# Quantised cross-attention with residual, normalisation and a centroid-gated feed-forward layer

A Trainium2 kernel in raw Bass, and a series of changes to it. Each change is traced through the code, then its result is given.

The kernel normalises 16 row tiles of `x`, quantises them to eight bits and transposes them. It then multiplies them by 32 quantised context tiles, 16 for each of two batches, and adds the product to the transposed input held in `XY`. The sync queue loads inputs and stores results, the gpsimd queue spills `y` to DRAM, the vector and scalar engines share normalising, quantising and dequantising, and the tensor engine accumulates in eight PSUM banks. Batch 0 is centred, squared and scaled while batch 1 is still in attention, and a feed-forward stage with split-precision weights and row masks follows. All order between engines comes from explicit semaphore counts, with the `x`, `xT` and spill transfers alternating between two semaphores by parity.

## The inputs

The reference program's inputs, by name, type and shape:

~~~text
x: float32 [2, 1024, 2048]
ctx_4096: float32 [2, 2048, 2048]
L0_xattn_x1_scale: float32 [1]
L0_xattn_x1_zp: float32 [1]
L0_xattn_x2_scale: float32 [1]
L0_xattn_x2_zp: float32 [1]
L0_ffn_weight: float32 [2048, 2048]
L0_ffn_bias: float32 [2048]
L0_ffn_centroids: float32 [64, 2048]
L0_ffn_assignments: int32 [2048]
~~~

## The kernel

This version passes the check below. Parts that the changes do not touch are left out, as marked.

~~~python
from contextlib import ExitStack
import concourse.bass as bass
from concourse import mybir
ALU = mybir.AluOpType
ACT = mybir.ActivationFunctionType
AX = mybir.AxisListType
F32 = mybir.dt.float32
F16 = mybir.dt.float16
BF16 = mybir.dt.bfloat16
U8 = mybir.dt.uint8
I32 = mybir.dt.int32
P = 128
EPS = 1e-5
TEMPERATURE = 0.1
THRESHOLD = 0.01
ROUND = 1.5 * 2.0 ** 23
ZMAX = 1792.0
XN_SCALE = 1024.0
SPLIT_TOP = 2.0 ** 14
def bass_xattn_ffn(nc, x, xT, ctx_t, params, w_t, cent_t, bias_t, assign_b, out_t):
    M, D = x.shape
    B, NT, HALVES, _, KH, _ = ctx_t.shape
    NK = HALVES * KH
    MB = M // B
    C = cent_t.shape[2]
    G = 512
    MT = MB // P
    OT = w_t.shape[0]
    GB, GA = MB // G, M // G
    T_ALL = B * NT
    assert B == 2 and NK * P == D and NT * P == D and OT == NT and MT == 8 and GB == 2
    y_dram = nc.dram_tensor("y_spill", (NT, P, M), F32, kind="Internal").ap()
    with ExitStack() as ctx:
        def sb(name, shape, dt):
            return ctx.enter_context(nc.sbuf_tensor(name, shape, dt))
        def sem(name):
            return ctx.enter_context(nc.semaphore(name))
        XY = sb("XY", [P, NT, M], F32)
        XYh = XY[:, :, :].rearrange("p n m -> p (n m)").bitcast(F16).rearrange("p (n m) -> p n m", n=NT)
        R0 = sb("R0", [P, 2 * NK * MB], U8)
        RX = sb("RX", [P, 2 * D * 4], U8)
        xu8 = sb("xu8", [P, D], U8)
        xq = sb("xq", [P, D], F16)
        RC = sb("RC", [P, 2, KH * P * 4], U8)
        cu8 = sb("cu8", [P, 2, KH * P], U8)
        RQ = sb("RQ", [P, 2 * NK * P * 2], U8)
# ... lines 47 to 68 left out
        XR = 4
        def xs(t):
            return XY[:, bass.ds(2 * (t % XR), 2), MB:2 * MB]
        def xs_part(t, c):
            return XY[:, 2 * (t % XR) + c // 2, MB + (c % 2) * G:MB + (c % 2) * G + G]
        def q1T(b, k):
            if b == 1:
                return q1T1[:, k, :]
            n, h = NT // 2 + k // 2, k % 2
            return XYh[:, n, 2 * MB + h * MB:2 * MB + (h + 1) * MB]
# ... lines 79 to 104 left out
        ps = [ctx.enter_context(nc.psum_tensor(f"ps{i}", [P, G], F32)) for i in range(8)]
        ps_t = [ps[4 + h][:, :].bitcast(F16).rearrange("p (k m) -> p k m", m=P) for h in range(2)]
        (x_in0, x_in1, c_in0, c_in1, par_in, xt_in0, xt_in1, misc_in, asg_in, cent_in, w_in0, w_in1, y_in0, y_in1,
         spilled0, spilled1, stored0, stored1) = [sem(n) for n in (
            "x_in0 x_in1 c_in0 c_in1 par_in xt_in0 xt_in1 misc_in asg_in cent_in w_in0 w_in1 y_in0 y_in1 "
            "spilled0 spilled1 stored0 stored1").split()]
        x_in, c_in, w_in, y_in, stored = [x_in0, x_in1], [c_in0, c_in1], [w_in0, w_in1], [y_in0, y_in1], [stored0, stored1]
        xt_in, spilled = [xt_in0, xt_in1], [spilled0, spilled1]
        consts, const_step, const_ready = [sem(n) for n in "consts const_step const_ready".split()]
        stat_step, var_ready, root_ready, rstd_step, norm_ready, u8_ready, xq_ready, tp_ready, q1_ready = [
            sem(n) for n in "stat_step var_ready root_ready rstd_step norm_ready u8_ready xq_ready tp_ready q1_ready".split()]
        cu8_ready, q2_ready, attn_ready, y_ready, acc_ready = [
            sem(n) for n in "cu8_ready q2_ready attn_ready y_ready acc_ready".split()]
        (mean_ready, mu_ready, xc_ready, sq_ready, accv_ready, varp_ready, vt_ready, vroot_ready, r_step, xn_ready, hi_ready,
         lo_ready) = [sem(n) for n in (
            "mean_ready mu_ready xc_ready sq_ready accv_ready varp_ready vt_ready vroot_ready r_step xn_ready "
            "hi_ready lo_ready").split()]
        wmax_ready, wall_ready, wscale_step, wscale_ready, whi_ready, wlo_ready = [
            sem(n) for n in "wmax_ready wall_ready wscale_step wscale_ready whi_ready wlo_ready".split()]
        cmax_ready, call_ready, cscale_step, chi_ready, clo_ready = [
            sem(n) for n in "cmax_ready call_ready cscale_step chi_ready clo_ready".split()]
        (logit_ready, soft_step, shift_ready, exp_ready, hits_ready, count_ready, csel_ready, rows_ready, rsel_ready,
         diag_ready, qb_ready, qbc_ready, onehot_step) = [sem(n) for n in (
            "logit_ready soft_step shift_ready exp_ready hits_ready count_ready csel_ready rows_ready rsel_ready "
            "diag_ready qb_ready qbc_ready onehot_step").split()]
        waited = sem("waited")
        dense_ready, masked_ready, final_step, osc_ready = [
            sem(n) for n in "dense_ready masked_ready final_step osc_ready".split()]
        banks = [[0, 1, 4, 5], [2, 3, 6, 7]]
        def place(o, g):
            if isinstance(o, int) and o < 2:
                return 1 + 2 * o + g if g < GB else 3 + 2 * o + g
            return GA * o + g + 1
        INV_S1, INV_S2, S12, NZI1, NZI2, D1, D2, SCRATCH = range(8)
        def wait(eng, s, value):
            if not (isinstance(value, int) and value <= 0):
                eng.wait_ge(s, value)
        def apart(eng, value):
            if not isinstance(value, int):
                eng.sem_inc(waited)
        def col(n):
            return cst[:, n:n + 1]
        block = ctx.enter_context(nc.Block())
        @block.sync
        def _(sp):
            def load_x(t, s):
                wait(sp, u8_ready, t - XR + 1)
                apart(sp, t)
                wait(sp, x_in[s], 8 * (t - s))
                apart(sp, t)
                sp.dma_start(xs(t), x[bass.ts(t, P), :].rearrange("p (h m) -> p h m", h=2)).then_inc(x_in[s], 16)
            def load_ctx(T):
                for h in range(2):
                    wait(sp, cu8_ready, 2 * T - 1 + h)
                    sp.dma_start(ctx_f[h], ctx_all[T, h]).then_inc(c_in[h], 16)
            ctx_all = ctx_t.rearrange("b n h p k m -> (b n) h p k m")
            xT_v = xT.rearrange("(n p) m -> n p m", p=P)
            def load_xT(b, n, s):
                sp.dma_start(XY[:, n, b * MB:(b + 1) * MB], xT_v[n, :, b * MB:(b + 1) * MB]).then_inc(xt_in[s], 16)
            sp.dma_start(par[:, :], params).then_inc(par_in, 16)
            load_x(0, 0)
            load_x(1, 1)
            load_ctx(0)
            load_xT(0, 0, 0)
            with sp.Fori(1, XR // 2) as j:
                for s in range(2):
                    load_x(2 * j + s, s)
            with sp.Fori(XR // 2, MT // 2) as j:
                for s in range(2):
                    load_x(2 * j + s, s)
            load_x(MT, 0)
            sp.dma_start(bias_sb[:, :], bias_t).then_inc(misc_in, 16)
            def feed0(i, s, last=False):
                for p in range(2):
                    n = 2 * i + p
                    load_ctx(n + 1)
                    if p == 0 and not last:
                        load_x(MT + i + 1, 1 - s)
                    if not (last and p == 1):
                        load_xT(0, n + 1, 1 - p)
            with sp.Fori(0, MT // 2 - 1) as j:
                for s in range(2):
                    feed0(2 * j + s, s)
            feed0(MT - 2, 0)
            feed0(MT - 1, 1, last=True)
            wait(sp, attn_ready, NT * GB)
            load_xT(1, 0, 0)
            def feed1(n, p):
                load_ctx(NT + n + 1)
                load_xT(1, n + 1, 1 - p)
            with sp.Fori(0, NT // 2 - 1) as i:
                for p in range(2):
                    feed1(2 * i + p, p)
            feed1(NT - 2, 0)
            wait(sp, cu8_ready, 2 * T_ALL)
            sp.dma_start(w_f[0], w_t[0]).then_inc(w_in[0], 16)
            wait(sp, attn_ready, T_ALL * GB)
            sp.dma_start(c_f, cent_t.rearrange("p k c -> p (k c)")).then_inc(cent_in, 16)
            sp.dma_start(w_f[1], w_t[1]).then_inc(w_in[1], 16)
            def load_w(o, s):
                wait(sp, wlo_ready, o - 1)
                sp.dma_start(w_f[s], w_t[o]).then_inc(w_in[s], 16)
            def load_y(o, s):
                sp.dma_start(yt[:, s, :], y_dram[o]).then_inc(y_in[s], 16)
            def store(o, s):
                wait(sp, final_step, 2 * GA * (o + 1))
                sp.dma_start(out_t[o], yt[:, s, :]).then_inc(stored[s], 16)
            wait(sp, lo_ready, T_ALL)
            for s in range(2):
                wait(sp, spilled[s], 16 * T_ALL // 2)
            load_y(0, 0)
            load_y(1, 1)
            load_w(2, 0)
            load_w(3, 1)
            for s in range(2):
                store(s, s)
                wait(sp, stored[s], 16)
                load_y(2 + s, s)
            with sp.Fori(1, OT // 2 - 1) as j:
                for s in range(2):
                    o = 2 * j + s
                    load_w(o + 2, s)
                    store(o, s)
                    wait(sp, stored[s], 16 * (j + 1))
                    load_y(o + 2, s)
            store(OT - 2, 0)
            for g in range(GA):
                wait(sp, final_step, 2 * (GA * (OT - 1) + g + 1))
                sp.dma_start(out_t[OT - 1, :, g * G:(g + 1) * G], yt[:, 1, g * G:(g + 1) * G]).then_inc(stored[1], 16)
            wait(sp, stored[0], 16 * (OT // 2))
            wait(sp, stored[1], 16 * (OT // 2 - 1 + GA))
        @block.gpsimd
        def _(pool):
            pool.memset(ident[:, :], 0.0).then_inc(consts, 1)
            pool.wait_ge(consts, 1)
            pool.affine_select(out=ident[:, :], in_=ident[:, :], compare_op=ALU.not_equal, fill=1.0,
                               base=0, pattern=[[-1, P]], channel_multiplier=1).then_inc(consts, 1)
            pool.memset(onesN[:, :], 1.0 / D).then_inc(consts, 1)
            pool.memset(ones16[:, :], 1.0).then_inc(consts, 1)
            pool.iota(cidx_i[:, :], pattern=[[0, 1]], base=0, channel_multiplier=1).then_inc(consts, 1)
            pool.wait_ge(consts, 5)
            pool.tensor_copy(cidx[:, :], cidx_i[:, :]).then_inc(consts, 1)
            def over_partitions(o, s):
                wait(pool, wmax_ready, o + 1)
                apart(pool, o)
                pool.partition_all_reduce(wst[:, s, 1:2], wst[:, s, 0:1], P, bass.bass_isa.ReduceOp.max).then_inc(wall_ready, 1)
            def spill_y(b, n, s):
                wait(pool, y_ready, (b * NT + n + 1) * GB)
                apart(pool, n)
                wait(pool, spilled[s], 8 * (b * NT + n - s))
                apart(pool, n)
                pool.dma_start(y_dram[n, :, b * MB:(b + 1) * MB], XY[:, n, b * MB:(b + 1) * MB]).then_inc(spilled[s], 16)
            for s in range(2):
                spill_y(0, s, s)
            with pool.Fori(1, NT // 2) as i:
                for s in range(2):
                    spill_y(0, 2 * i + s, s)
            with pool.Fori(0, NT // 2) as i:
                for s in range(2):
                    spill_y(1, 2 * i + s, s)
            over_partitions(0, 0)
            pool.wait_ge(cmax_ready, 1)
            pool.partition_all_reduce(wst[:, 2, 1:2], wst[:, 2, 0:1], P, bass.bass_isa.ReduceOp.max).then_inc(call_ready, 1)
            over_partitions(1, 1)
            pool.wait_ge(consts, 6)
            pool.wait_ge(attn_ready, T_ALL * GB)
            pool.wait_ge(varp_ready, GB)
            for h in range(D // G):
                part = slice(h * G, (h + 1) * G)
                pool.dma_start(asg_i, assign_b[:, part]).then_inc(asg_in, 16)
                pool.wait_ge(asg_in, 16 * (h + 1))
                pool.tensor_copy(asg_f, asg_i).then_inc(onehot_step, 1)
                pool.wait_ge(onehot_step, 5 * h + 1)
                pool.tensor_scalar(asg_n, asg_f, 0.0, float(C), ALU.is_lt, ALU.mult).then_inc(onehot_step, 1)
                pool.wait_ge(onehot_step, 5 * h + 2)
                pool.tensor_tensor(asg_f, asg_f, asg_n, ALU.add).then_inc(onehot_step, 1)
                pool.wait_ge(onehot_step, 5 * h + 3)
                pool.tensor_scalar(asg_f, asg_f, 0.0, float(C - 1), ALU.max, ALU.min).then_inc(onehot_step, 1)
                pool.wait_ge(onehot_step, 5 * h + 4)
                pool.tensor_scalar(onehot[:, part], asg_f, cidx[:, 0:1], None, ALU.is_equal).then_inc(onehot_step, 1)
                pool.wait_ge(onehot_step, 5 * h + 5)
            with pool.Fori(1, OT // 2) as j:
                for s in range(2):
                    over_partitions(2 * j + s, s)
        @block.scalar
        def _(act):
            def root(t, s):
                wait(act, var_ready, t + 1)
                act.activation(vst[:, s, 1:2], vst[:, s, 0:1], ACT.Sqrt).then_inc(root_ready, 1)
            def to_u8(t, s):
                wait(act, norm_ready, t + 1)
                wait(act, xq_ready, t)
                apart(act, t)
                act.activation(xu8[:, :].rearrange("p (h m) -> p h m", h=2), xs(t), ACT.Identity, bias=par[:, 1:2]).then_inc(u8_ready, 1)
            def place_q1T(b, t, m):
                for h in range(2):
                    wait(act, tp_ready, 2 * t + h + 1)
                    apart(act, m)
                    if b == 0:
                        dst = XYh[:, NT // 2 + 4 * h:NT // 2 + 4 * h + 4, 2 * MB:4 * MB].rearrange(
                            "p n (h m) -> p n h m", h=2)[:, :, :, bass.ts(m, P)]
                        src = ps_t[h].rearrange("p (n h) m -> p n h m", h=2)
                    else:
                        dst, src = q1T1[:, 8 * h:8 * h + 8, bass.ts(m, P)], ps_t[h]
                    act.activation(dst, src, ACT.Copy).then_inc(q1_ready, 1)
            def dequant_ctx(T, p):
                for h in range(2):
                    wait(act, cu8_ready, 2 * T + h + 1)
                    if h == 0:
                        wait(act, attn_ready, (T - 1) * GB)
                    act.activation(q2[:, p, KH * h:KH * (h + 1), :], cu[h], ACT.Identity, bias=col(NZI2)).then_inc(q2_ready, 1)
            def quant_ctx(T):
                for h in range(2):
                    act.wait_ge(c_in[h], 16 * (T + 1))
                    wait(act, q2_ready, 2 * T - 1 + h)
                    act.activation(cu[h], ctx_f[h], ACT.Identity, scale=col(INV_S2), bias=par[:, 3:4]).then_inc(cu8_ready, 1)
            def square(b, j, s):
                wait(act, xc_ready, b * NT + j + 1)
                wait(act, accv_ready, b * NT + j - 1)
                apart(act, j)
                act.activation(TT[s], XY[:, j, b * MB:(b + 1) * MB], ACT.Square).then_inc(sq_ready, 1)
            def high(b, j, s):
                wait(act, xn_ready, b * NT + j + 1)
                apart(act, j)
                act.activation(XYh[:, j, 2 * b * MB:(2 * b + 1) * MB], TT[s], ACT.Copy).then_inc(hi_ready, 1)
            def mean_rows(b):
                for g in range(GB):
                    wait(act, mean_ready, GB * b + g + 1)
                    act.activation(MR[:, g * G:(g + 1) * G], ps[4 + g][:, :], ACT.Copy).then_inc(mu_ready, 1)
            def std_rows(b):
                wait(act, vt_ready, b + 1)
                act.activation(TT[0], MR, ACT.Sqrt).then_inc(vroot_ready, 1)
            act.wait_ge(const_ready, 1)
            root(0, 0)
            root(1, 1)
            to_u8(0, 0)
            dequant_ctx(0, 0)
            def rows(t, s):
                root(t + 1, 1 - s)
                to_u8(t, s)
                place_q1T(0, t - 1, t - 1)
            rows(1, 1)
            with act.Fori(1, MT // 2) as j:
                for s in range(2):
                    rows(2 * j + s, s)
            def step0(i, s, last=False):
                if not last:
                    root(MT + i + 1, 1 - s)
                to_u8(MT + i, s)
                if isinstance(i, int) and i == 0:
                    place_q1T(0, MT - 1, MT - 1)
                else:
                    place_q1T(1, MT + i - 1, i - 1)
                dequant_ctx(2 * i + 1, 1)
                dequant_ctx(2 * i + 2, 0)
            for s in range(2):
                step0(s, s)
            with act.Fori(1, MT // 2 - 1) as j:
                for s in range(2):
                    step0(2 * j + s, s)
            step0(MT - 2, 0)
            step0(MT - 1, 1, last=True)
            place_q1T(1, 2 * MT - 1, MT - 1)
            mean_rows(0)
            def square0(i):
                for p in range(2):
                    quant_ctx(NT + 2 * i + p + 1)
                    dequant_ctx(NT + 2 * i + p + 1, 1 - p)
                    for s in range(2):
                        square(0, 4 * i + 2 * p + s, s)
            square0(0)
            with act.Fori(1, NT // 4) as i:
                square0(i)
            std_rows(0)
            with act.Fori(0, NT // 4 - 1) as i:
                for p in range(2):
                    quant_ctx(NT + NT // 2 + 2 * i + p + 1)
                    dequant_ctx(NT + NT // 2 + 2 * i + p + 1, 1 - p)
                    for s in range(2):
                        high(0, 4 * i + 2 * p + s, s)
            quant_ctx(T_ALL - 1)
            dequant_ctx(T_ALL - 1, 1)
            for s in range(4):
                high(0, NT - 4 + s, s % 2)
            def high_w(o, s):
                wait(act, wscale_ready, o + 1)
                if isinstance(o, int) and o < 2:
                    act.wait_ge(attn_ready, T_ALL * GB)
                elif isinstance(o, int) and o < 4:
                    act.wait_ge(dense_ready, place(o - 2, GA - 1))
                else:
                    act.wait_ge(dense_ready, GA * (o - 1))
                act.activation(w_hi[s].rearrange("p k o -> p (k o)"), w_f[s], ACT.Identity,
                               scale=wst[:, s, 4:5]).then_inc(whi_ready, 1)
            mean_rows(1)
            high_w(0, 0)
            act.wait_ge(cscale_step, 4)
            act.activation(c_hi, c_f, ACT.Identity, scale=wst[:, 2, 4:5]).then_inc(chi_ready, 1)
            for j in range(6):
                square(1, j, j % 2)
            high_w(1, 1)
            with act.Fori(3, NT // 2) as i:
                for s in range(2):
                    square(1, 2 * i + s, s)
            std_rows(1)
            with act.Fori(0, NT // 2) as i:
                for s in range(2):
                    high(1, 2 * i + s, s)
            for b in range(B):
                act.wait_ge(shift_ready, b + 1)
                act.activation(soft, soft, ACT.Exp, scale=wst[:, 2, 6:7]).then_inc(exp_ready, 1)
            for r in range(GA):
                act.wait_ge(qb_ready, r + 1)
                act.activation(q_bc[:, r * G:(r + 1) * G], ps[7 - r % 2][:, :], ACT.Copy).then_inc(qbc_ready, 1)
            def mask_rows(o, s):
                wait(act, osc_ready, o + 1)
                for g in range(GA):
                    act.wait_ge(dense_ready, place(o, g))
                    wait(act, final_step, 2 * (GA * o + g) - 2)
                    apart(act, o)
                    act.activation(t_out[g % 2], ps[banks[s][g]][:, :], ACT.Identity, scale=osc[:, s, :],
                                   bias=bcol(o)).then_inc(masked_ready, 1)
            def bcol(o):
                return rsel[:, 1, o:o + 1] if isinstance(o, int) else rsel[:, 1, bass.ds(o, 1)]
            act.wait_ge(rsel_ready, 2)
            for s in range(2):
                mask_rows(s, s)
                high_w(2 + s, s)
            with act.Fori(1, OT // 2 - 1) as j:
                for s in range(2):
                    mask_rows(2 * j + s, s)
# ... lines 436 to 439 left out
        def _(dve):
            steps = [0]
            def link(ins):
                steps[0] += 1
                ins.then_inc(const_step, 1)
                dve.wait_ge(const_step, steps[0])
# ... lines 446 to 461 left out
            def stats(t, s):
                dve.wait_ge(x_in[s], 8 * (t - s) + 16)
                apart(dve, t)
                for c in range(4):
                    last = dve.bn_stats(bnst[:, s, c, :], xs_part(t, c))
                last.then_inc(stat_step, 1)
                dve.wait_ge(stat_step, 2 * t + 1)
                apart(dve, t)
                dve.bn_aggr(mv[:, s, :], bnst[:, s, :, :].rearrange("p a b -> p (a b)")).then_inc(stat_step, 1)
                dve.wait_ge(stat_step, 2 * t + 2)
                dve.tensor_scalar(vst[:, s, 0:1], mv[:, s, 1:2], EPS, None, ALU.add).then_inc(var_ready, 1)
            def normalise(t, s):
                v, r, y, a = [vst[:, s, n:n + 1] for n in range(4)]
                dve.wait_ge(root_ready, t + 1)
                dve.reciprocal(y, r).then_inc(rstd_step, 1)
                dve.wait_ge(rstd_step, 4 * t + 1)
                dve.scalar_tensor_tensor(out=a, in0=y, scalar=v, in1=y, op0=ALU.mult, op1=ALU.mult).then_inc(rstd_step, 1)
                dve.wait_ge(rstd_step, 4 * t + 2)
                dve.tensor_scalar(a, a, -0.5, 1.5, ALU.mult, ALU.add).then_inc(rstd_step, 1)
                dve.wait_ge(rstd_step, 4 * t + 3)
                dve.scalar_tensor_tensor(out=a, in0=a, scalar=y, in1=col(INV_S1), op0=ALU.mult, op1=ALU.mult).then_inc(rstd_step, 1)
                dve.wait_ge(rstd_step, 4 * t + 4)
                dve.tensor_scalar(xs(t), xs(t), mv[:, s, 0:1], a, ALU.subtract, ALU.mult).then_inc(norm_ready, 1)
            def to_f16(t):
                dve.wait_ge(u8_ready, t + 1)
                wait(dve, tp_ready, 2 * t)
                dve.tensor_scalar(xq[:, :], xu8[:, :], col(NZI1), None, ALU.add).then_inc(xq_ready, 1)
            def quant_ctx(T):
                for h in range(2):
                    dve.wait_ge(c_in[h], 16 * (T + 1))
                    wait(dve, q2_ready, 2 * T - 1 + h)
                    dve.tensor_scalar(cu[h], ctx_f[h], col(INV_S2), par[:, 3:4], ALU.mult, ALU.add).then_inc(cu8_ready, 1)
            def add_attention(b, n, p):
                for g in range(GB):
                    dve.wait_ge(attn_ready, GB * (b * NT + n) + g + 1)
                    if g == 0:
                        dve.wait_ge(xt_in[p], 8 * (b * NT + n - p) + 16)
                    yv = XY[:, n, b * MB + g * G:b * MB + (g + 1) * G]
                    dve.scalar_tensor_tensor(out=yv, in0=ps[2 * p + g][:, :], scalar=col(S12), in1=yv,
                                             op0=ALU.mult, op1=ALU.add).then_inc(y_ready, 1)
            def add_sum(b, n):
                dve.wait_ge(y_ready, GB * (b * NT + n + 1))
                yv = XY[:, n, b * MB:(b + 1) * MB]
                if isinstance(n, int) and n == 0:
                    dve.tensor_copy(accs[b], yv).then_inc(acc_ready, 1)
                else:
                    dve.wait_ge(acc_ready, b * NT + n)
                    dve.tensor_tensor(accs[b], accs[b], yv, ALU.add).then_inc(acc_ready, 1)
            def centre(b, j, s):
                dve.wait_ge(spilled[s], 8 * (b * NT + j - s) + 16)
                v = XY[:, j, b * MB:(b + 1) * MB]
                dve.tensor_tensor(v, v, MR, ALU.subtract).then_inc(xc_ready, 1)
            def add_square(b, j, s):
                dve.wait_ge(sq_ready, b * NT + j + 1)
                if isinstance(j, int) and j == 0:
                    dve.tensor_copy(accs[b], TT[s]).then_inc(accv_ready, 1)
                else:
                    dve.wait_ge(accv_ready, b * NT + j)
                    dve.tensor_tensor(accs[b], accs[b], TT[s], ALU.add).then_inc(accv_ready, 1)
            def inverse_std(b):
                base = 4 * b
                for g in range(GB):
                    dve.wait_ge(varp_ready, GB * b + g + 1)
                    last = dve.tensor_scalar(MR[:, g * G:(g + 1) * G], ps[4 + g][:, :], EPS, None, ALU.add)
                last.then_inc(vt_ready, 1)
                dve.wait_ge(vroot_ready, b + 1)
                dve.reciprocal(TT[0], TT[0]).then_inc(r_step, 1)
                dve.wait_ge(r_step, base + 1)
                dve.tensor_tensor(TT[1], TT[0], TT[0], ALU.mult).then_inc(r_step, 1)
                dve.wait_ge(r_step, base + 2)
                dve.scalar_tensor_tensor(out=MR, in0=TT[1], scalar=-0.5, in1=MR, op0=ALU.mult, op1=ALU.mult).then_inc(r_step, 1)
                dve.wait_ge(r_step, base + 3)
                dve.scalar_tensor_tensor(out=MR, in0=MR, scalar=1.5, in1=TT[0], op0=ALU.add, op1=ALU.mult).then_inc(r_step, 1)
                dve.wait_ge(r_step, base + 4)
            def scale_rows(b, j, s):
                wait(dve, hi_ready, b * NT + j - 1)
                wait(dve, lo_ready, b * NT + j - 1)
                dve.scalar_tensor_tensor(out=TT[s], in0=XY[:, j, b * MB:(b + 1) * MB], scalar=XN_SCALE, in1=MR,
                                         op0=ALU.mult, op1=ALU.mult).then_inc(xn_ready, 1)
            def low(b, j, s):
                dve.wait_ge(hi_ready, b * NT + j + 1)
                dve.tensor_tensor(XYh[:, j, (2 * b + 1) * MB:(2 * b + 2) * MB], TT[s],
                                  XYh[:, j, 2 * b * MB:(2 * b + 1) * MB], ALU.subtract).then_inc(lo_ready, 1)
            stats(0, 0)
            stats(1, 1)
            normalise(0, 0)
            quant_ctx(0)
            def rows(t, s):
                stats(t + 1, 1 - s)
                to_f16(t - 1)
                normalise(t, s)
            rows(1, 1)
            with dve.Fori(1, MT // 2) as j:
                for s in range(2):
                    rows(2 * j + s, s)
            def step0(i, s, last=False):
                if not last:
                    stats(MT + i + 1, 1 - s)
                to_f16(MT + i - 1)
                normalise(MT + i, s)
                for p in range(2):
                    n = 2 * i + p
                    quant_ctx(n + 1)
                    add_attention(0, n, p)
                    add_sum(0, n)
            for s in range(2):
                step0(s, s)
            with dve.Fori(1, MT // 2 - 1) as j:
                for s in range(2):
                    step0(2 * j + s, s)
            step0(MT - 2, 0)
            step0(MT - 1, 1, last=True)
            to_f16(2 * MT - 1)
            dve.wait_ge(mu_ready, GB)
            def half1(i, j, part):
                for p in range(2):
                    n = 2 * i + p
                    for s in range(2):
                        part(2 * j + p, s)
                    add_attention(1, n, p)
                    add_sum(1, n)
            def centre_part(jj, s):
                j = 2 * jj + s
                centre(0, j, s)
                if isinstance(j, int) and j == 0:
                    return
                add_square(0, j - 1, 1 - s)
            def scale_part(jj, s):
                j = 2 * jj + s
                scale_rows(0, j, s)
                if isinstance(j, int) and j == 0:
                    return
                low(0, j - 1, 1 - s)
            half1(0, 0, centre_part)
            with dve.Fori(1, NT // 4) as i:
                half1(i, i, centre_part)
            add_square(0, NT - 1, 1)
            inverse_std(0)
            half1(NT // 4, 0, scale_part)
            with dve.Fori(1, NT // 4) as i:
                half1(NT // 4 + i, i, scale_part)
            low(0, NT - 1, 1)
            def scale_chain(slot, from_sem, count, step, base):
                big, e, inv_e, sc, inv = [wst[:, slot, n:n + 1] for n in (1, 2, 3, 4, 5)]
                dve.wait_ge(from_sem, count)
                dve.tensor_scalar(big, big, 2.0 ** -100, None, ALU.max).then_inc(step, 1)
                dve.wait_ge(step, base + 1)
                dve.tensor_scalar(wbits[:, slot, :], big.bitcast(I32), 0x7F800000, None, ALU.bitwise_and).then_inc(step, 1)
                dve.wait_ge(step, base + 2)
                e = wbits[:, slot, :].bitcast(F32)
                dve.reciprocal(inv_e, e).then_inc(step, 1)
                dve.wait_ge(step, base + 3)
                dve.tensor_scalar(inv, e, 1.0 / SPLIT_TOP / XN_SCALE, None, ALU.mult)
                return inv_e, sc
            def scale_w(o, s):
                inv_e, sc = scale_chain(s, wall_ready, o + 1, wscale_step, 3 * o)
                dve.tensor_scalar(sc, inv_e, SPLIT_TOP, None, ALU.mult).then_inc(wscale_ready, 1)
            def max_w(o, s):
                dve.wait_ge(w_in[s], 16 * (o // 2 + 1))
                dve.tensor_reduce(wst[:, s, 0:1], w_f[s], AX.X, ALU.max, apply_absolute_value=True).then_inc(wmax_ready, 1)
            def low_w(o, s):
                dve.wait_ge(whi_ready, o + 1)
                dve.scalar_tensor_tensor(out=w_lo[s].rearrange("p k o -> p (k o)"), in0=w_f[s], scalar=wst[:, s, 4:5],
                                         in1=w_hi[s].rearrange("p k o -> p (k o)"), op0=ALU.mult, op1=ALU.subtract)\
                   .then_inc(wlo_ready, 1)
            def centre1(i):
                for s in range(2):
                    j = 2 * i + s
                    centre(1, j, s)
                    if not (isinstance(j, int) and j == 0):
                        add_square(1, j - 1, 1 - s)
            def scale1(i):
                for s in range(2):
                    j = 2 * i + s
                    scale_rows(1, j, s)
                    if not (isinstance(j, int) and j == 0):
                        low(1, j - 1, 1 - s)
            max_w(0, 0)
            scale_w(0, 0)
            dve.wait_ge(cent_in, 16)
            dve.tensor_reduce(wst[:, 2, 0:1], c_f, AX.X, ALU.max, apply_absolute_value=True).then_inc(cmax_ready, 1)
            inv_e, sc = scale_chain(2, call_ready, 1, cscale_step, 0)
            dve.tensor_scalar(sc, inv_e, SPLIT_TOP, None, ALU.mult).then_inc(cscale_step, 1)
            dve.wait_ge(cscale_step, 4)
            dve.tensor_scalar(wst[:, 2, 6:7], wst[:, 2, 5:6], 1.0 / TEMPERATURE, None, ALU.mult).then_inc(clo_ready, 1)
            low_w(0, 0)
            dve.wait_ge(chi_ready, 1)
# ... lines 649 to 655 left out
            low_w(1, 1)
            with dve.Fori(3, NT // 2) as i:
                centre1(i)
            add_square(1, NT - 1, 1)
            inverse_std(1)
            scale1(0)
            with dve.Fori(1, NT // 2) as i:
                scale1(i)
            low(1, NT - 1, 1)
            sv = soft.rearrange("p (t c) -> p t c", c=C)
            mx, sm, rc = [sst[:, n, :] for n in range(3)]
            def wide(v):
                return v.unsqueeze(2).to_broadcast([P, MT, C])
            def slink(ins, count=[0]):
                count[0] += 1
                ins.then_inc(soft_step, 1)
                dve.wait_ge(soft_step, count[0])
# ... lines 673 to 698 left out
            def out_scale(o, s):
                wait(dve, masked_ready, GA * (o - 1))
                dve.wait_ge(wscale_ready, o + 1)
                r = rsel[:, 0, o:o + 1] if isinstance(o, int) else rsel[:, 0, bass.ds(o, 1)]
                dve.tensor_tensor(osc[:, s, :], wst[:, s, 5:6], r, ALU.mult).then_inc(osc_ready, 1)
            def finish(o, s):
                dve.wait_ge(y_in[s], 16 * (o // 2 + 1))
                for g in range(GA):
                    n = GA * o + g
                    dve.wait_ge(masked_ready, n + 1)
                    dve.tensor_tensor(t_out[g % 2], t_out[g % 2], q_bc[:, g * G:(g + 1) * G], ALU.mult).then_inc(final_step, 1)
                    dve.wait_ge(final_step, 2 * n + 1)
                    yv = yt[:, s, g * G:(g + 1) * G]
                    dve.tensor_tensor(yv, yv, t_out[g % 2], ALU.add).then_inc(final_step, 1)
            def finish_and_next(o, s, more=True):
                out_scale(o, s)
                if more:
                    max_w(o + 2, s)
                finish(o, s)
                if more:
                    scale_w(o + 2, s)
                    low_w(o + 2, s)
            for s in range(2):
                finish_and_next(s, s)
            with dve.Fori(1, OT // 2 - 1) as j:
                for s in range(2):
                    finish_and_next(2 * j + s, s)
# ... lines 726 to 728 left out
        def _(pe):
            def transposes(t):
                pe.wait_ge(xq_ready, t + 1)
                for h in range(2):
                    wait(pe, q1_ready, 2 * t - 1 + h)
                    for k in range(8):
                        last = pe.transpose(ps_t[h][:, k, :], xq[:, (8 * h + k) * P:(8 * h + k + 1) * P], ident[:, :])
                    last.then_inc(tp_ready, 1)
            def attention(b, n, p, frac):
                T = b * NT + n
                pe.wait_ge(q2_ready, 2 * T + 2)
                for g in range(GB):
                    wait(pe, y_ready, GB * (T - 2) + g + 1)
                    acc = ps[2 * p + g][:, :]
                    if frac:
                        for k in range(NK):
                            qm = q1T(b, k)[:, g * G:(g + 1) * G]
                            for c in range(3):
                                one = dparts[:, 0, c:c + 1].to_broadcast([P, G])
                                two = dparts[:, 1, c:c + 1].to_broadcast([P, P])
                                pe.matmul(acc, q2[:, p, k, :], one, start=(k == 0 and c == 0), stop=False)
                                pe.matmul(acc, two, qm, start=False, stop=False)
                                for e in range(3):
                                    pe.matmul(acc, dparts[:, 1, e:e + 1].to_broadcast([P, P]), one, start=False, stop=False)
                    for k in range(NK):
                        last = pe.matmul(acc, q2[:, p, k, :], q1T(b, k)[:, g * G:(g + 1) * G],
                                         start=(k == 0 and not frac), stop=(k == NK - 1))
                    last.then_inc(attn_ready, 1)
            def mean(b, done, s, count):
                for g in range(GB):
                    if g == 0:
                        pe.wait_ge(done, count)
                    pe.matmul(ps[4 + g][:, :], onesN[:, :], accs[b][:, g * G:(g + 1) * G], start=True, stop=True).then_inc(s, 1)
# ... lines 762 to 764 left out
            def batch0(frac):
                def step0(i):
                    transposes(MT - 1 + i)
                    if isinstance(i, int) and i == 0:
                        pe.wait_ge(q1_ready, 2 * MT)
                    attention(0, 2 * i, 0, frac)
                    attention(0, 2 * i + 1, 1, frac)
                step0(0)
                with pe.Fori(1, MT) as i:
                    step0(i)
            def batch1(frac):
                with pe.Fori(0, NT // 4) as i:
                    for p in range(2):
                        attention(1, 2 * i + p, p, frac)
                mean(0, accv_ready, varp_ready, NT)
                with pe.Fori(NT // 4, NT // 2) as i:
                    for p in range(2):
                        attention(1, 2 * i + p, p, frac)
            pe.wait_ge(const_ready, 1)
            fraction = pe.value_load(flag[0:1, 0:1], min_val=0, max_val=2)
            def either(part):
                with pe.If(fraction != 0):
                    part(True)
                with pe.Else():
                    part(False)
            either(batch0)
# ... lines 791 to 795 left out
            def logits(b):
                for t in range(MT):
                    acc = ps[6 + b][:, t * C:(t + 1) * C]
                    for k in range(NK):
                        hi = XYh[:, k, 2 * b * MB + t * P:2 * b * MB + (t + 1) * P]
                        lo = XYh[:, k, (2 * b + 1) * MB + t * P:(2 * b + 1) * MB + (t + 1) * P]
                        ch, cl = c_hi[:, k * C:(k + 1) * C], c_lo[:, k * C:(k + 1) * C]
                        pe.matmul(acc, hi, ch, start=(k == 0), stop=False)
                        pe.matmul(acc, hi, cl, start=False, stop=False)
                        last = pe.matmul(acc, lo, ch, start=False, stop=(k == NK - 1))
                last.then_inc(logit_ready, 1)
            def dense(s, g, follow=False):
                b, mg = g // GB, g % GB
                acc = ps[banks[s][g]][:, :]
                for k in range(NK):
                    if follow:
                        pe.wait_ge(lo_ready, NT + k + 1)
                    hi = XYh[:, k, 2 * b * MB + mg * G:2 * b * MB + (mg + 1) * G]
                    lo = XYh[:, k, (2 * b + 1) * MB + mg * G:(2 * b + 1) * MB + (mg + 1) * G]
                    pe.matmul(acc, w_hi[s][:, k, :], hi, start=(k == 0), stop=False)
                    pe.matmul(acc, w_hi[s][:, k, :], lo, start=False, stop=False)
                    last = pe.matmul(acc, w_lo[s][:, k, :], hi, start=False, stop=(k == NK - 1))
                last.then_inc(dense_ready, 1)
# ... lines 819 to 845 left out
            for g in range(2, GA):
                dense(1, g)
            with pe.Fori(1, OT // 2) as j:
                for s in range(2):
                    pe.wait_ge(wlo_ready, 2 * j + s + 1)
# ... lines 851 to 854 left out
def kernel(x, ctx_4096, L0_xattn_x1_scale, L0_xattn_x1_zp, L0_xattn_x2_scale, L0_xattn_x2_zp,
           L0_ffn_weight, L0_ffn_bias, L0_ffn_centroids, L0_ffn_assignments):
    import numpy as np
    import concourse.bacc as bacc
    from concourse.bass_utils import run_bass_kernel_spmd
    b, rows, d = x.shape
# ... lines 861 to 875 left out
    args = [nc.dram_tensor(f"in_{k}", a.shape, mybir.dt.from_np(a.dtype), kind="ExternalInput").ap()
            for k, a in arrays.items()]
    args.append(nc.dram_tensor("out_t", (n, P, b * rows), F32, kind="ExternalOutput").ap())
# ... lines 879 to 883 left out
~~~

## The check

Each version is built for the chip and then run in the instruction-level simulator with its race detector on. The run must end, and the outputs must be finite and agree with the reference within bounds. A version can fail by a data race (a PSUM bank conflict among them), a semaphore race, a deadlock, NaN or inf, wrong values, a read of memory that it has not written, or a refusal by the build. The simulator fills memory that was never written with NaN and refuses most reads of bytes that still belong to an earlier tile.

## Change 1, to the kernel above

~~~diff
--- before.py
+++ after.py
@@ -149,7 +149,6 @@
         def _(sp):
             def load_x(t, s):
                 wait(sp, u8_ready, t - XR + 1)
-                apart(sp, t)
                 wait(sp, x_in[s], 8 * (t - s))
                 apart(sp, t)
                 sp.dma_start(xs(t), x[bass.ts(t, P), :].rearrange("p (h m) -> p h m", h=2)).then_inc(x_in[s], 16)
@@ -251,17 +250,11 @@
             def spill_y(b, n, s):
                 wait(pool, y_ready, (b * NT + n + 1) * GB)
                 apart(pool, n)
-                wait(pool, spilled[s], 8 * (b * NT + n - s))
-                apart(pool, n)
                 pool.dma_start(y_dram[n, :, b * MB:(b + 1) * MB], XY[:, n, b * MB:(b + 1) * MB]).then_inc(spilled[s], 16)
-            for s in range(2):
-                spill_y(0, s, s)
-            with pool.Fori(1, NT // 2) as i:
-                for s in range(2):
-                    spill_y(0, 2 * i + s, s)
-            with pool.Fori(0, NT // 2) as i:
-                for s in range(2):
-                    spill_y(1, 2 * i + s, s)
+            for b in range(B):
+                with pool.Fori(0, NT // 2) as i:
+                    for s in range(2):
+                        spill_y(b, 2 * i + s, s)
             over_partitions(0, 0)
             pool.wait_ge(cmax_ready, 1)
             pool.partition_all_reduce(wst[:, 2, 1:2], wst[:, 2, 0:1], P, bass.bass_isa.ReduceOp.max).then_inc(call_ready, 1)
~~~

This change removes the `apart` between the two waits of `load_x`, and in `spill_y` it removes the wait on `spilled[s]` with its `apart` and folds the spill loops into one per batch. Two things are to be checked: whether `load_x` still honours both waits before its `dma_start`, and whether each count that `centre` awaits on `spilled[s]` proves that its own spill has landed.

`wait(sp, u8_ready, t - XR + 1)` and `wait(sp, x_in[s], 8 * (t - s))` still precede the `dma_start` in `load_x`, each on its own semaphore. The removed `apart` only did `eng.sem_inc(waited)`, which touches neither count. At t = 4 the waits need `u8_ready` at 1 and `x_in0` at 32. Both are still honoured.

In `spill_y` the wait left before each `pool.dma_start` is the one on `y_ready`. Before `centre(0, 0, 0)`, the vector engine's `add_sum(0, 15)` has already seen `y_ready` at 32, so spills n = 0, 2, ..., 14 may all be in flight on `spilled0`, worth 8 × 16 = 128.

`centre(0, 0, 0)` awaits 16. The Trainium skill's page "DMA: Bandwidth & Descriptors" says that 16 engines each add 1 independently, and that two DMAs in flight on one semaphore can fill a count early. Engines finished with spills 0 and 2 can supply the 16 while another still reads `XY[:, 0, 0:MB]`. The count does not prove spill 0, and `centre` then overwrites that row in place: a semaphore race on `spilled0`.

Verdict: it fails with a semaphore race.

Result: the version failed with a semaphore race.

~~~text
SemaphoreRace: DVE (I-2492) waits for semaphore $114 spilled0 >= 16, which can be met by Pool (I-535) (incremented it to 16) and also by Pool (I-535) (incremented it to 128): on hardware the wait may pass after either.
~~~

## Change 2, to the kernel above

~~~diff
--- before.py
+++ after.py
@@ -378,11 +378,9 @@
             std_rows(0)
             with act.Fori(0, NT // 4 - 1) as i:
                 for p in range(2):
-                    quant_ctx(NT + NT // 2 + 2 * i + p + 1)
                     dequant_ctx(NT + NT // 2 + 2 * i + p + 1, 1 - p)
                     for s in range(2):
                         high(0, 4 * i + 2 * p + s, s)
-            quant_ctx(T_ALL - 1)
             dequant_ctx(T_ALL - 1, 1)
             for s in range(4):
                 high(0, NT - 4 + s, s % 2)
~~~

This change removes the scalar engine's `quant_ctx` calls that follow `std_rows(0)`, leaving the `dequant_ctx` and `high` calls around them. Two things are to be checked: whether `cu8_ready` still reaches every count that `dequant_ctx` and the sync engine's `load_ctx` await in that stretch, and whether `cu[h]` holds the quantised values of the right context tile when `dequant_ctx` reads it.

Each `quant_ctx(T)` adds 2 to `cu8_ready`. The vector engine covers T = 0 to 16, which is 34, and `square0` on the scalar engine covers T = 17 to 24, which is 16 more. The removed calls supplied the other 14, for T = 25 to 31, that make up the 64 of `2 * T_ALL`. The count now ends at 50. The first `dequant_ctx` after `std_rows(0)` has T = 25 and waits for 2 × 25 + 1 = 51. `load_ctx(26)` on the sync queue also waits for 51. Neither can pass.

`load_ctx(25)` needs only 49 and 50, so `ctx_f` receives tile 25, but `cu[h]` still holds tile 24. The stuck wait keeps `dequant_ctx(25)` from reading those stale bytes.

The rest stops behind the scalar engine. `high(0, 0, 0)` comes after the stuck wait, so `low(0, 0, 0)` on the vector engine finds `hi_ready` at 0 and needs 1. Its `add_attention(1, 8, 0)` is never reached, so `y_ready` stays at 48 while `spill_y` needs 50. The tensor engine's tile 25 needs `q2_ready` at 52 and has 50. Every engine is parked: a deadlock.

Verdict: it deadlocks.

Result: the version deadlocked.

~~~text
DeadlockException: Deadlock detected!
simulate(): machine quiescent with 6 timeline(s) still parked — deadlock:
  The program has branches, so an instruction said to be still to come may never run.
  Core 0: SP is stuck at I-10042 (FusedRegOps, just before kernel.py:159): cu8_ready (Sem130) is 50 and must be >= 51. Everything found on this core that adds to it has run; DVE I-2472 (TensorScalarPtr, kernel.py:491) is the last in program order.
  Core 0: ACT is stuck at I-10096 (FusedRegOps, just before kernel.py:315): cu8_ready (Sem130) is 50 and must be >= 51. Everything found on this core that adds to it has run; DVE I-2472 (TensorScalarPtr, kernel.py:491) is the last in program order.
[cut]
~~~

## Change 3, to the kernel above

~~~diff
--- before.py
+++ after.py
@@ -149,9 +149,7 @@
         def _(sp):
             def load_x(t, s):
                 wait(sp, u8_ready, t - XR + 1)
-                apart(sp, t)
                 wait(sp, x_in[s], 8 * (t - s))
-                apart(sp, t)
                 sp.dma_start(xs(t), x[bass.ts(t, P), :].rearrange("p (h m) -> p h m", h=2)).then_inc(x_in[s], 16)
             def load_ctx(T):
                 for h in range(2):
~~~

This change removes both `apart` calls from `load_x`, so its waits on `u8_ready` and `x_in[s]` and its `dma_start` follow one another directly. Two things are to be checked: whether both register-valued waits still hold back the `dma_start` into `xs(t)` with no `sem_inc` between them, and whether any instruction depends on the counts that `load_x` added to `waited`.

`load_x` runs for t = 0 to 15, with s the parity of t. At t = 4 the first wait needs `u8_ready` at 1, so `to_u8(0)` has read `xs(0)`, the slot that load 4 refills. `to_u8(0)` itself waited for `norm_ready`, so `normalise(0, 0)` was done with the slot too. The second wait needs `x_in0` at 32, so loads 0 and 2 have landed, 16 each. At t = 2 and 3 the first wait would ask for -1 and 0, so the helper `wait` emits none, for slots not yet used.

The Trainium skill's page "DMA: Bandwidth & Descriptors" states that semaphore waits happen on the issuing sequencer before dispatch. The two waits name different semaphores, and `sem_inc(waited)` changed neither. Both still hold back the transfer.

The consumers of a load name other counts: `stats(4, 0)` waits for `x_in0` at 48, and the next refill of that slot waits on `u8_ready`. `waited` also collects increments from the scalar, vector and gpsimd engines in no one fixed order, so it marks no particular step of `load_x`. The loads keep their order without it.

Verdict: it passes the check.

Result: the version passed the check.

## Change 4, on top of change 3

~~~diff
--- before.py
+++ after.py
@@ -249,17 +249,11 @@
             def spill_y(b, n, s):
                 wait(pool, y_ready, (b * NT + n + 1) * GB)
                 apart(pool, n)
-                wait(pool, spilled[s], 8 * (b * NT + n - s))
-                apart(pool, n)
                 pool.dma_start(y_dram[n, :, b * MB:(b + 1) * MB], XY[:, n, b * MB:(b + 1) * MB]).then_inc(spilled[s], 16)
-            for s in range(2):
-                spill_y(0, s, s)
-            with pool.Fori(1, NT // 2) as i:
-                for s in range(2):
-                    spill_y(0, 2 * i + s, s)
-            with pool.Fori(0, NT // 2) as i:
-                for s in range(2):
-                    spill_y(1, 2 * i + s, s)
+            for b in range(B):
+                with pool.Fori(0, NT // 2) as i:
+                    for s in range(2):
+                        spill_y(b, 2 * i + s, s)
             over_partitions(0, 0)
             pool.wait_ge(cmax_ready, 1)
             pool.partition_all_reduce(wst[:, 2, 1:2], wst[:, 2, 0:1], P, bass.bass_isa.ReduceOp.max).then_inc(call_ready, 1)
~~~

This change removes from `spill_y` the wait on `spilled[s]` and the `apart` after it, and replaces the separate spill loops with one full loop per batch. Two things are to be checked: whether the new loops issue every spill in the former order with the same `s`, and whether every count awaited on `spilled[s]` by `centre` proves that its own spill has finished reading `XY`.

The version it starts from issues batch 0 as n = 0, 1, then 2 to 15 from `Fori(1, NT // 2)`, then batch 1 as 0 to 15. The new code runs `Fori(0, NT // 2)` once per batch, eight trips of two spills with n = 2 * i + s. These are the same 32 spills in the same order, 16 on each semaphore, so the loops keep the sequence.

`centre(b, j, s)` awaits `8 * (b * NT + j - s) + 16`, one 16 for each spill so far of that parity. The removed wait let a spill start only once the earlier ones on its semaphore had added their full 16. What remains is the wait on `y_ready`, already 32 when `add_sum(0, 15)` passes, ahead of the first `centre`. Eight batch-0 spills, 128 increments, can then be open on `spilled0`.

The Trainium skill's page "DMA: Bandwidth & Descriptors" says that a DMA's 16 engines each add 1 as they finish. Increments from spill 2, or any even one up to 14, can complete the 16 that `centre(0, 0, 0)` awaits while spill 0 still reads `XY[:, 0, 0:MB]`. That row is then overwritten: a semaphore race on `spilled0`.

Verdict: it fails with a semaphore race.

Result: the version failed with a semaphore race.

~~~text
SemaphoreRace: DVE (I-2488) waits for semaphore $114 spilled0 >= 16, which can be met by Pool (I-531) (incremented it to 16) and also by Pool (I-531) (incremented it to 128): on hardware the wait may pass after either.
~~~
